# A change to a kernel

A Trainium2 kernel in raw Bass. Each change is traced through the code before it is run; then its result is given, and at the end why.

## The inputs

From the reference program:

~~~python
kernel_name = 'mk_decoder_preln_d1_seqx_r8_a9c4f9'
~~~

The reference program's inputs, by name, type and shape:

~~~text
x: float32 [32, 100, 256]
ctx_512: float32 [32, 1444, 64]
L0_attn_Wq: float32 [256, 256]
L0_attn_bq: float32 [256]
L0_attn_Wk: float32 [256, 256]
L0_attn_bk: float32 [256]
L0_attn_Wv: float32 [256, 256]
L0_attn_bv: float32 [256]
L0_attn_Wg: float32 [256, 256]
L0_attn_bg: float32 [256]
L0_attn_Wo: float32 [256, 256]
L0_attn_bo: float32 [256]
L0_attn_gn_w: float32 [256]
L0_attn_gn_b: float32 [256]
L0_attn_decay: float32 [16]
L0_xattn_Wq: float32 [2048, 256]
L0_xattn_w_kc_q: float32 [16, 128, 192]
L0_xattn_w_kc_kv: float32 [16, 128, 64]
L0_xattn_W_qr: float32 [16, 192, 64]
L0_xattn_W_kr: float32 [16, 64, 64]
L0_xattn_Wo: float32 [256, 2048]
L0_ffn_w1: float32 [704, 256]
L0_ffn_w2: float32 [704, 256]
L0_ffn_w3: float32 [256, 704]
~~~

## The kernel

This version passes the check below. Parts that the changes do not touch are left out, as marked.

~~~python
from contextlib import ExitStack
import numpy as np
import concourse.bass as bass
from concourse import mybir
F32 = mybir.dt.float32
F32R = mybir.dt.float32r
ALU = mybir.AluOpType
ACT = mybir.ActivationFunctionType
AX = mybir.AxisListType
B, S, E = 32, 100, 256
H, HD = 16, 16
L, DC = 1444, 64
K, DQ, R = 128, 192, 64
F = 704
P = 128
EC = E // P
GB = 4
NG = B // GB
GT = GB * S
EPS = 1e-5
class Signal:
    def __init__(self, ctx, nc, name, each, credit=0):
        self.sem = ctx.enter_context(nc.semaphore(name))
        self.each, self.credit = each, credit
    def at(self, k, count):
        return k * self.each + (count + self.credit)
class Transfer:
    def __init__(self, ctx, nc, name, credit=0, amount=16):
        self.sems = [ctx.enter_context(nc.semaphore(name + str(parity))) for parity in range(2)]
        self.credit, self.amount = credit, amount
    def done(self, k, parity):
        return k * (self.amount // 2) + (self.amount - self.amount // 2 * parity + self.credit)
def wait(eng, sem, value):
    if not (isinstance(value, int) and value <= 0):
        eng.wait_ge(sem, value)
class Ahead:
    def __init__(self, ctx, nc, name):
        self.ctx, self.nc, self.name, self.loads = ctx, nc, name, []
# ... lines 39 to 46 left out
    def wait(self, eng):
        eng.wait_ge(self.loaded, 16 * len(self.loads))
# ... lines 49 to 51 left out
        for parity in (1, 0):
            slot(i * 2 + (2 - parity), parity, True)
    slot(NG - 1, 1, False)
def is_first(k):
    return isinstance(k, int) and k == 0
def is_at(n, value):
    return isinstance(n, int) and n == value
# ... lines 59 to 61 left out
        for parity in (1, 0):
# ... lines 63 to 68 left out
        def sb(name, shape, dt=F32):
            return ctx.enter_context(nc.sbuf_tensor("a_" + name, shape, dt))
        def ps(name, shape):
            return ctx.enter_context(nc.psum_tensor("a_" + name, shape, F32))
        def sig(name, each, credit=0):
            return Signal(ctx, nc, "a_" + name, each, credit)
# ... lines 75 to 101 left out
        kT = sb("kT", [P, EC, GT])
# ... lines 103 to 105 left out
        qm = sb("qm", [P, EC, 8, GT])
# ... lines 107 to 109 left out
        den = sb("den", [S, GB, H])
# ... lines 111 to 125 left out
        ring = ps("ring", [P, 2, 512])
# ... lines 127 to 146 left out
        unit = sig("ring_unit_filled", 10, 10)
# ... lines 148 to 337 left out
            def normalise(k, parity, half):
                dve.wait_ge(row_rstd.sem, row_rstd.at(k, 1))
                dve.wait_ge(unit.sem, unit.at(k - 1, 2))
                for b in half:
                    dve.tensor_scalar(xn[:, b], x[:, parity, b], mv[:, b, 0:1], rstd[:, b:b + 1],
                                      ALU.subtract, ALU.mult).then_inc(xn_ready.sem, 1)
# ... lines 344 to 623 left out
HP = H // 2
# ... lines 625 to 632 left out
        def sb(name, shape, dt=F32):
            return ctx.enter_context(nc.sbuf_tensor("w_" + name, shape, dt))
# ... lines 635 to 639 left out
        bank = ctx.enter_context(nc.psum_tensor("w_bank", [P, 8, 512], F32))
        loaded, filled, copied = sem("loaded"), sem("filled"), sem("copied")
# ... lines 642 to 693 left out
def phase_queries(nc, d, t, ahead):
    wch, wcl, ac, cosq, sinq = (t[n] for n in ("wch", "wcl", "ac", "cosq", "sinq"))
    with ExitStack() as ctx:
        def sb(name, shape, dt=F32):
            return ctx.enter_context(nc.sbuf_tensor("q_" + name, shape, dt))
        def ps(name, shape):
            return ctx.enter_context(nc.psum_tensor("q_" + name, shape, F32))
        def sig(name, each, credit=0):
            return Signal(ctx, nc, "q_" + name, each, credit)
# ... lines 703 to 712 left out
        rot = sb("rot", [P, 4, 6, GT])
        mid = sb("mid", [P, 2, 2, GT])
# ... lines 715 to 720 left out
        krot = sb("krot", [LP, 2, LC, DC])
        kdiff = sb("kdiff", [LP, LC - 1, DC])
        cosk, sink = ahead[0].cosk, ahead[0].sink
        pT = ps("pT", [P, EC, 512])
        pq = ps("pq", [P, 4, 512])
# ... lines 726 to 736 left out
        xn_turned = sig("xn_turned", EC, EC)
# ... lines 738 to 746 stand in the diff
# ... lines 747 to 750 left out
        k_rotated = sig("k_rotated", 2 * GB)
# ... lines 752 to 757 stand in the diff
                sp.wait_ge(xn_ready.sem, xn_ready.at(k - 2, GB))
                src = d["x1"][bass.ds(k * GB, GB)].rearrange("b s e -> s b e")
                sp.dma_start(x[:, parity], src).then_inc(x_loaded.sems[parity], 16)
            def load_k(k, j):
                wait(sp, k_terms.sem, k_terms.at(k, 4 * (j - 1)))
                rows = d["ctx"][bass.ds(k * GB + j, 1)].rearrange("b l e -> (b l) e")
# ... lines 764 to 813 left out
        def _(pool):
            pool.memset(mhalf[:], -0.5).then_inc(constants.sem, 1)
            pool.wait_ge(constants.sem, 1)
            def rows_rstd(k):
# ... lines 818 to 829 stand in the diff
                pool.wait_ge(k_loaded[i % 2].sem, k_loaded[i % 2].at(k, 32 * (i // 2 + 1)))
                wait(pool, k_rotated.sem, k_rotated.at(k, 2 * i))
# ... lines 832 to 834 left out
                for to, frm in ((slice(0, half), slice(half, DC)), (slice(half, DC), slice(0, half))):
                    pool.tensor_tensor(kt2[:, :, to], kraw[:, i % 2, :, frm], sink[:, :, to],
                                       ALU.mult).then_inc(k_terms.sem, 1)
            def rope_sum(k, i):
                pool.wait_ge(k_terms.sem, k_terms.at(k, 4 * (i + 1)))
                wait(pool, k_stored[i % 2].sem, k_stored[i % 2].at(k, 32 * (i // 2)))
# ... lines 841 to 855 stand in the diff
            pool.wait_ge(midtab_loaded.sem, 16)
            ahead[0].wait(pool)
            for_groups(pool, slot)
        @block.scalar
        def _(act):
            act.sem_inc(mid_copied.sem, mid_copied.credit)
            def copy_high(k, parity):
                act.wait_ge(q_filled.sem, q_filled.at(k - 2, MC))
                for c in range(EC):
                    act.wait_ge(xn_turned.sem, xn_turned.at(k, c + 1))
# ... lines 866 to 876 stand in the diff
# ... lines 877 to 879 left out
                act.copy(qsh[:, buf, :, p % 2], pp[:, p % 2, 0:GT].rearrange("e (b s) -> e b s", b=GB)
# ... lines 881 to 887 stand in the diff
# ... lines 888 to 897 left out
        def _(dve):
# ... lines 899 to 910 left out
            def normalise(k, parity):
                dve.wait_ge(row_rstd.sem, row_rstd.at(k, 1))
                dve.wait_ge(xn_turned.sem, xn_turned.at(k - 1, EC))
                for b in range(GB):
                    dve.tensor_scalar(xn[:, b], x[:, parity, b], mv[:, b, 0:1], rstd[:, b:b + 1],
                                      ALU.subtract, ALU.mult).then_inc(xn_ready.sem, 1)
            def split_low(k, parity):
                dve.wait_ge(q_filled.sem, q_filled.at(k - 2, MC))
                for c in range(EC):
# ... lines 920 to 954 stand in the diff
# ... lines 955 to 964 left out
# ... lines 965 to 971 stand in the diff
        def _(pe):
# ... lines 973 to 975 left out
            def turn_xn(k):
                pe.wait_ge(xn_ready.sem, xn_ready.at(k, GB))
                pe.wait_ge(x_low.sem, x_low.at(k - 1, EC))
                for c in range(EC):
                    for b in range(GB):
                        mm = pe.transpose(pT[:, c, b * S:(b + 1) * S], xn[:, b, c * P:(c + 1) * P], ident[0:S, 0:S])
# ... lines 982 to 991 stand in the diff
                    mm = pe.matmul(pq[:, m % 4, 0:GT], w[:, kc, cols], xx[:, parity, kc],
# ... lines 993 to 1000 stand in the diff
                        mm = pe.matmul(pp[DC * side:DC * side + DC, p % 2, 0:GT], ac[:, 2 * p + side, j],
                                       rot[:, p % 4, 3 * side + j], start=j == 0, stop=j == 2)
# ... lines 1003 to 1026 left out
        rows = np.concatenate([e, (e + DQ // 2) % DQ, rest, (rest + DQ // 2) % DQ])
# ... lines 1028 to 1030 left out
    for side in range(2):
# ... lines 1032 to 1037 left out
    top, bottom = slice(0, DC), slice(DC, P)
    cosq, sinq = by_chunk(cos), by_chunk(turned)
# ... lines 1040 to 1046 left out
LC = 12
LP = -(-L // LC)
LFULL = L // LC
LREST = L - LFULL * LC
QROWS = H * S
HALF = QROWS // 2
MB = 7
MR = -(-HALF // MB)
BANK = HALF // 2
# ... lines 1056 to 1060 left out
def block_rows(r):
# ... lines 1062 to 1081 stand in the diff
    ahead.woT = ahead.tensor("woT", [K, H, E], d["xWoT"].rearrange("(h k) e -> k h e", k=K))
# ... lines 1083 to 1086 left out
def phase_cross_attention(nc, d, ahead):
    with ExitStack() as ctx:
        def sb(name, shape, dt=F32):
            return ctx.enter_context(nc.sbuf_tensor("x_" + name, shape, dt))
        def ps(name, shape):
            return ctx.enter_context(nc.psum_tensor("x_" + name, shape, F32))
        def sig(name, each, credit=0):
            return Signal(ctx, nc, "x_" + name, each, credit)
        def transfer(name, amount, credit=0):
            return Transfer(ctx, nc, "x_" + name, credit, amount)
# ... lines 1097 to 1101 left out
        kd = sb("kd", [LP, LC - 1, 2, DC])
        kv = sb("kv", [LP, 2, LC, DC])
# ... lines 1104 to 1110 stand in the diff
        negm = sb("negm", [MR, 2 * MB])
        mrow = sb("mrow", [2 * MB, MR], F32R)
# ... lines 1113 to 1115 left out
        ctxs = sb("ctxs", [P, 2, BANK])
        dens = sb("dens", [P, 2, BANK])
        few = sb("few", [S, H])
        rden = sb("rden", [P, 2, BANK])
        ctxn = sb("ctxn", [P, 2, BANK])
        xr = sb("xr", [S, 2, E])
        x2 = sb("x2", [S, 2, E])
# ... lines 1123 to 1139 stand in the diff
                return n + (2 if u[1] < 2 else 1) <= B - 1
# ... lines 1141 to 1154 stand in the diff
        kv_loaded = transfer("kv_loaded", 16)
        xr_loaded = transfer("xr_loaded", 16, 16)
# ... lines 1157 to 1159 left out
        dh_copied = sig("step_high_copied", 3, 3)
        max_ready = sig("maxima_ready", 1, 1)
# ... lines 1162 to 1165 left out
        rden_loaded = sig("inverses_loaded", 32, 32)
        ctx_normed = sig("context_normed", 2, 2)
# ... lines 1168 to 1170 left out
        acc_done = sig("sums_added", LC - 1, 3)
        ctx_saved = sig("context_saved", 1)
# ... lines 1173 to 1175 left out
        def in_turn(eng, slot):
# ... lines 1177 to 1183 left out
            slot(B - 1, 1)
        @block.sync
# ... lines 1186 to 1200 stand in the diff
            def load_kv(n, parity):
                wait(sp, av_done.sem, av_done.at(n - 1, 0))
                sp.dma_start(kv[:, parity].rearrange("p c e -> p (c e)"),
                             d["kr"][bass.ds(n, 1)].rearrange("b p e -> (b p) e")).then_inc(kv_loaded.sems[parity], 16)
# ... lines 1205 to 1234 stand in the diff
                    sp.dma_start(mq[DC * j:DC * j + 1, parity].bitcast(F32),
# ... lines 1236 to 1243 stand in the diff
                sp.dma_start(few[:], d["den"].rearrange("(a b) -> a b", b=H)).then_inc(den_loaded.sem, 16)
                sp.wait_ge(den_inverted.sem, den_inverted.at(n, 1))
                sp.dma_start(d["rden"].rearrange("(a b) -> a b", b=H), few[:]).then_inc(rden_stored.sem, 16)
                sp.wait_ge(rden_stored.sem, rden_stored.at(n, 16))
                for s in range(2):
                    sp.dma_start(rden[DC * s:DC * s + DC].rearrange("e j n -> e (j n)"),
                                 d["rden"][s * HALF:(s + 1) * HALF].unsqueeze(0).broadcast_to([DC, HALF])
# ... lines 1251 to 1279 stand in the diff
            slot(0, 0)
# ... lines 1281 to 1292 left out
        def _(pool):
# ... lines 1294 to 1297 left out
            pool.sem_inc(acc_done.sem, acc_done.credit)
# ... lines 1299 to 1309 stand in the diff
                    first = prob[0:rows, 0] if c == 1 else acc[0:rows, parity]
                    if c > 1:
# ... lines 1312 to 1323 stand in the diff
                    act.wait_ge(av_done.sem, av_done.at(n, c - 3))
                    act.wait_ge(acc_done.sem, acc_done.at(n, max(c - 4, 1) if c >= PR else c - 3))
                act.wait_ge(s_filled.sem, s_filled.at(n, 2 * c + u + 1))
# ... lines 1327 to 1346 stand in the diff
                act.copy(ctxs[:], pav[:, :, 0:BANK]).then_inc(ctx_saved.sem, 1)
# ... lines 1348 to 1357 stand in the diff
                        if not is_at(n, -1):
                            exponentials(n, c, u)
# ... lines 1360 to 1367 stand in the diff
                copy_keys(-2, i)
            in_turn(act, slot)
            save_context(B)
            for j in range(2):
                save_den(B, j)
        @block.vector
        def _(dve):
# ... lines 1375 to 1410 stand in the diff
                        if not made_at(n, u):
                            continue
                        if u[0] == "out":
                            output(n, parity)
# ... lines 1415 to 1433 stand in the diff
            dve.wait_ge(memset.sem, N_MEMSET)
# ... lines 1435 to 1449 stand in the diff
                for s in range(2):
# ... lines 1451 to 1456 left out
            def scores(n, parity, c, u):
                rows, a = rows_of(c), start_of(c)
                cols = slice(u * BANK, (u + 1) * BANK)
                halves = [slice(DC * j, DC * j + DC) for j in range(2)]
# ... lines 1461 to 1468 stand in the diff
                        mm = pe.matmul(psc[0:rows, u, j, 0:BANK], k[part, parity, a:a + rows], q[part, parity, cols],
# ... lines 1470 to 1490 left out
            def turn(bank, i, chunk):
                a = span[i][0]
                for c in range(4 * i, 4 * i + 4):
                    rows, b = rows_of(c), start_of(c) - a
                    mm = pe.transpose(ring[:, bank, b:b + rows],
# ... lines 1496 to 1507 stand in the diff
                        pe.wait_ge(kd_loaded.sem, kd_loaded.at(n + 1, 32))
# ... lines 1509 to 1515 stand in the diff
                                       start=True, stop=True)
                elif u[0] == "out":
                    for h in range(H // 2):
                        if h % 4 == 0:
                            wait(pe, ctx_normed.sem, ctx_normed.at(n - 1, h // 4 + 1))
# ... lines 1521 to 1540 stand in the diff
                        if u[0] == "scores":
# ... lines 1542 to 1566 left out
        last = np.zeros((1, LC, DC), np.float32)
# ... lines 1568 to 1582 left out
def phase_ffn(nc, d, ahead):
    with ExitStack() as ctx:
        def sb(name, shape, dt=F32):
            return ctx.enter_context(nc.sbuf_tensor("f_" + name, shape, dt))
        def ps(name, shape):
            return ctx.enter_context(nc.psum_tensor("f_" + name, shape, F32))
        def sig(name, each, credit=0):
            return Signal(ctx, nc, "f_" + name, each, credit)
# ... lines 1591 to 1597 left out
        part = sb("part", [P, 3, 24])
# ... lines 1599 to 1622 left out
        totals = sig("totals_filled", 0)
# ... lines 1624 to 1730 left out
            def normalise(k, parity):
                dve.wait_ge(row_rstd.sem, row_rstd.at(k, 1))
                dve.wait_ge(xn_turned.sem, xn_turned.at(k - 1, EC))
                for b in range(GB):
                    dve.tensor_scalar(xn[:, b], x[:, parity, b], mv[:, b, 0:1], rstd[:, b:b + 1],
                                      ALU.subtract, ALU.mult).then_inc(xn_ready.sem, 1)
# ... lines 1737 to 1892 left out
~~~

## The check

Each version is built for the chip and then run in the instruction-level simulator with its race detector on. The run must end, and the outputs must be finite and agree with the reference within bounds. A version can fail by a data race, a semaphore race, a deadlock, NaN or inf, wrong values, a read of memory that it has not written, or a refusal by the build. The simulator fills memory that was never written with NaN and refuses most reads of bytes that still belong to an earlier tile.

## Change 1, to the kernel above

~~~diff
--- before.py
+++ after.py
@@ -738,9 +738,9 @@
         x_high = sig("x_high_ready", EC)
         x_low = sig("x_low_ready", EC, EC)
         q_filled = sig("q_filled", MC, 2 * MC)
-        q_rotated = sig("q_outer_rotated", 2 * HP, 4)
-        mid_copied = sig("q_middle_copied", HP, 2)
-        mid_rotated = sig("q_middle_rotated", HP, 2)
+        q_rotated = sig("q_rotated", 5 * HP // 2, 5)
+        mid_copied = sig("q_middle_copied", HP // 2, 1)
+        mid_rotated = sig("q_middle_rotated", HP // 2, 1)
         p_filled = sig("q_absorbed", HP, 4)
         p_high = sig("q_absorbed_high", HP)
         p_copied = sig("q_absorbed_split", HP, 2)
@@ -752,6 +752,8 @@
         k_diffed = sig("k_diffed", GB)
         k_stored = [Signal(ctx, nc, f"q_k_stored{i}", 64) for i in range(2)]
         block = ctx.enter_context(nc.Block())
+        def rotations(p):
+            return p // 2 * 5 + p % 2 * 3
         @block.sync
         def _(sp):
             def load(k, parity):
@@ -818,12 +820,12 @@
                 pool.wait_ge(row_veps.sem, row_veps.at(k, 1))
                 pool.tensor_tensor(rstd[:], veps[:], mhalf[:], ALU.pow).then_inc(row_rstd.sem, 1)
             def rotate_middle(k, p):
-                pool.wait_ge(mid_copied.sem, mid_copied.at(k, p + 1))
+                pool.wait_ge(mid_copied.sem, mid_copied.at(k, p // 2 + 1))
                 pool.wait_ge(p_filled.sem, p_filled.at(k, p - 3))
                 for i, place in enumerate((2, 5)):
                     mul = pool.tensor_tensor(
                         rot[:, p % 4, place].rearrange("e (b s) -> e b s", b=GB),
-                        mid[:, p % 2, i].rearrange("e (b s) -> e b s", b=GB),
+                        mid[:, p // 2 % 2, i].rearrange("e (b s) -> e b s", b=GB),
                         midtab[:, i].unsqueeze(1).broadcast_to([P, GB, S]), ALU.mult)
                 mul.then_inc(mid_rotated.sem, 1)
             def rope_products(k, i):
@@ -841,15 +843,23 @@
                 wait(pool, k_diffed.sem, k_diffed.at(k, i - 1))
                 for part in (slice(0, LC // 2), slice(LC // 2, LC)):
                     pool.tensor_tensor(krot[:, i % 2, part], kt1[:, part], kt2[:, part], ALU.add).then_inc(k_rotated.sem, 1)
+            def key_steps(k, i):
+                pool.wait_ge(k_rotated.sem, k_rotated.at(k, 2 * i + 2))
+                wait(pool, k_stored[(i + 1) % 2].sem, k_stored[(i + 1) % 2].at(k, 32 * ((i + 1) // 2)))
+                for part in (slice(0, LC // 2), slice(LC // 2, LC - 1)):
+                    step = pool.tensor_tensor(kdiff[:, part], krot[:, i % 2, 1 + part.start:1 + part.stop],
+                                              krot[:, i % 2, part], ALU.subtract)
+                step.then_inc(k_diffed.sem, 1)
             def slot(k, parity, more):
                 for p in range(HP):
-                    rotate_middle(k, p)
-                    if p == 1 and more:
+                    if p == 2 and more:
                         rows_rstd(k + 1)
                     if p % 2 == 0:
                         rope_products(k, p // 2)
                     else:
+                        rotate_middle(k, p)
                         rope_sum(k, p // 2)
+                        key_steps(k, p // 2)
             pool.sem_inc(mid_rotated.sem, mid_rotated.credit)
             pool.memset(kraw[:], 0.0).then_inc(k_zeroed.sem, 1)
             rows_rstd(0)
@@ -866,11 +876,11 @@
                     act.copy(xh[:, parity, c], pT[:, c, 0:GT]).then_inc(x_high.sem, 1)
             def copy_middle(k, p):
                 m = 3 * p + 1
-                act.wait_ge(mid_rotated.sem, mid_rotated.at(k, p - 1))
+                act.wait_ge(mid_rotated.sem, mid_rotated.at(k, p // 2 - 1))
                 act.wait_ge(q_filled.sem, q_filled.at(k, m + 1))
                 for i in range(2):
                     for side in range(2):
-                        cp = act.copy(mid[DC * side:DC * side + DC, p % 2, i], pq[DC * i:DC * i + DC, m % 4, 0:GT])
+                        cp = act.copy(mid[DC * side:DC * side + DC, p // 2 % 2, i], pq[DC * i:DC * i + DC, m % 4, 0:GT])
                 cp.then_inc(mid_copied.sem, 1)
             def copy_absorbed(k, p):
                 buf = (p // 2) % 2
@@ -881,7 +891,8 @@
                          ).then_inc(p_high.sem, 1)
             def slot(k, parity, more):
                 for p in range(HP):
-                    copy_middle(k, p)
+                    if p % 2 == 1:
+                        copy_middle(k, p)
                     if p == 0 and not is_first(k):
                         copy_absorbed(k - 1, HP - 2)
                         copy_absorbed(k - 1, HP - 1)
@@ -920,35 +931,32 @@
                     dve.wait_ge(x_high.sem, x_high.at(k, c + 1))
                     dve.tensor_tensor(xl[:, parity, c], pT[:, c, 0:GT], xh[:, parity, c].bitcast(F32),
                                       ALU.subtract).then_inc(x_low.sem, 1)
-            def table(t, c):
-                return t[:, c].unsqueeze(1).broadcast_to([P, GB, S])
-            def rotate_outer(k, p):
+            def table(t, c, rows):
+                return t[rows, c].unsqueeze(1).broadcast_to([rows.stop - rows.start, GB, S])
+            def rotate(k, p):
+                full, top, bottom = slice(0, P), slice(0, DC), slice(DC, P)
+                steps = [(0, ((full, cosq, full, 0), (full, sinq, full, 1))),
+                         (1, ((top, cosq, top, 2), (top, sinq, bottom, 2), (bottom, cosq, top, 5), (bottom, sinq, bottom, 5))),
+                         (2, ((full, cosq, full, 3), (full, sinq, full, 4)))]
                 dve.wait_ge(p_filled.sem, p_filled.at(k, p - 3))
-                for c, first in ((0, 0), (2, 3)):
+                for c, ops in steps:
+                    if c == 1 and p % 2 == 1:
+                        continue
                     m = 3 * p + c
                     dve.wait_ge(q_filled.sem, q_filled.at(k, m + 1))
-                    for place, tab in ((first, cosq), (first + 1, sinq)):
+                    for rows, tab, to, place in ops:
                         mul = dve.tensor_tensor(
-                            rot[:, p % 4, place].rearrange("e (b s) -> e b s", b=GB),
-                            pq[:, m % 4, 0:GT].rearrange("e (b s) -> e b s", b=GB), table(tab, c), ALU.mult)
+                            rot[to, p % 4, place].rearrange("e (b s) -> e b s", b=GB),
+                            pq[rows, m % 4, 0:GT].rearrange("e (b s) -> e b s", b=GB), table(tab, c, rows), ALU.mult)
                     mul.then_inc(q_rotated.sem, 1)
             def low_absorbed(k, p):
                 buf = (p // 2) % 2
                 dve.wait_ge(p_high.sem, p_high.at(k, p + 1))
                 dve.tensor_tensor(qsl[:, buf, :, p % 2], pp[:, p % 2, 0:GT].rearrange("e (b s) -> e b s", b=GB),
                                   qsh[:, buf, :, p % 2].bitcast(F32), ALU.subtract).then_inc(p_copied.sem, 1)
-            def key_steps(k, i):
-                dve.wait_ge(k_rotated.sem, k_rotated.at(k, 2 * i + 2))
-                wait(dve, k_stored[(i + 1) % 2].sem, k_stored[(i + 1) % 2].at(k, 32 * ((i + 1) // 2)))
-                dve.tensor_tensor(kdiff[:], krot[:, i % 2, 1:LC], krot[:, i % 2, 0:LC - 1],
-                                  ALU.subtract).then_inc(k_diffed.sem, 1)
             def slot(k, parity, more):
                 for p in range(HP):
-                    rotate_outer(k, p)
-                    if p % 2 == 1 and p >= 3:
-                        key_steps(k, (p - 3) // 2)
-                    if p == 1 and not is_first(k):
-                        key_steps(k - 1, GB - 1)
+                    rotate(k, p)
                     if p == 0 and not is_first(k):
                         low_absorbed(k - 1, HP - 2)
                         low_absorbed(k - 1, HP - 1)
@@ -965,7 +973,6 @@
             normalise(0, 0)
             split_low(0, 0)
             for_groups(dve, slot)
-            key_steps(NG - 1, GB - 1)
             low_absorbed(NG - 1, HP - 2)
             low_absorbed(NG - 1, HP - 1)
         @block.tensor
@@ -982,10 +989,10 @@
                     mm.then_inc(xn_turned.sem, 1)
             def project(k, parity, m):
                 before, c = (m - 4) // 3, (m - 4) % 3
-                if c == 1:
-                    pe.wait_ge(mid_copied.sem, mid_copied.at(k, before + 1))
+                if c == 1 and before % 2 == 1:
+                    pe.wait_ge(mid_copied.sem, mid_copied.at(k, before // 2 + 1))
                 else:
-                    pe.wait_ge(q_rotated.sem, q_rotated.at(k, 2 * before + 1 + c // 2))
+                    pe.wait_ge(q_rotated.sem, q_rotated.at(k, rotations(before) + 1 + (c if before % 2 == 0 else c // 2)))
                 cols = slice(m * P, (m + 1) * P)
                 terms = [(w, xx, kc) for w, xx in ((wch, xh), (wch, xl), (wcl, xh)) for kc in range(EC)]
                 for n, (w, xx, kc) in enumerate(terms):
@@ -993,8 +1000,9 @@
                                    start=n == 0, stop=n == len(terms) - 1)
                 mm.then_inc(q_filled.sem, 1)
             def absorb(k, p):
-                pe.wait_ge(q_rotated.sem, q_rotated.at(k, 2 * p + 2))
-                pe.wait_ge(mid_rotated.sem, mid_rotated.at(k, p + 1))
+                pe.wait_ge(q_rotated.sem, q_rotated.at(k, rotations(p + 1)))
+                if p % 2 == 1:
+                    pe.wait_ge(mid_rotated.sem, mid_rotated.at(k, p // 2 + 1))
                 pe.wait_ge(p_copied.sem, p_copied.at(k, p - 1))
                 for j in range(3):
                     for side in range(2):
@@ -1062,20 +1070,54 @@
     return min(MR, HALF - r * MR)
 class Ring:
     def __init__(self, ctx, nc, name, units, first, last_units, last):
-        self.index = {u: n for n, u in enumerate(units)}
-        self.last_index = {u: n for n, u in enumerate(last_units)}
-        self.last = last
-        self.each = len(units) // 2
-        assert len(units) % 2 == 0 and len(first) % 2 == 0 and units[-len(first):] == first
-        self.credit = self.each - len(first) // 2
+        self.units, self.last, self.where, self.last_where = units, last, {}, {}
         self.filled = [ctx.enter_context(nc.semaphore(f"{name}_filled{i}")) for i in range(2)]
-        self.read = [ctx.enter_context(nc.semaphore(f"{name}_read{i}")) for i in range(2)]
-    def place(self, n, unit):
+        self.read = [ctx.enter_context(nc.semaphore(f"{name}_read{i}")) for i in range(3)]
+        self.banks, single = {}, 0
+        for u in units:
+            self.banks[u] = (0, 1) if u[0] == "max" else (single % 2,)
+            single += u[0] != "max"
+        self.each = self.count(units, self.where)
+        self.first = self.count(first, {})
+        self.count([u for n, u in last_units], self.last_where, last_units)
+    def reader(self, u):
+        return 2 if u[0] == "max" else self.banks[u][0]
+    def count(self, units, where, keys=None):
+        totals = {("filled", i): 0 for i in range(2)} | {("read", i): 0 for i in range(3)}
+        for n, u in enumerate(units):
+            for b in self.banks[u]:
+                totals["filled", b] += 1
+            totals["read", self.reader(u)] += 1
+            where[keys[n] if keys else u] = dict(totals)
+        return totals
+    def credit(self, what, i):
+        return self.each[what, i] - self.first[what, i]
+    def value(self, n, u, what, i):
+        each = self.each[what, i]
         if isinstance(n, int) and n >= self.last:
-            i = self.last_index[(n,) + unit]
-            return i % 2, (self.last + 2) * self.each + i // 2 + 1
-        i = self.index[unit]
-        return i % 2, n * self.each + (2 * self.each + i // 2 + 1)
+            return (self.last + 2) * each + self.last_where[n, u][what, i]
+        return n * each + (2 * each + self.where[u][what, i])
+    def fill(self, n, u):
+        return [(self.filled[b], self.value(n, u, "filled", b)) for b in self.banks[u]]
+    def release(self, n, u):
+        i = self.reader(u)
+        return self.read[i], self.value(n, u, "read", i)
+    def earlier(self, n, u):
+        found, seen = [], []
+        for b in self.banks[u]:
+            if isinstance(n, int) and n >= self.last:
+                keys = [(self.last - 1, v) for v in self.units] + list(self.last_where)
+                place = keys.index((n, u))
+                m, v = next(key for key in reversed(keys[:place]) if b in self.banks[key[1]])
+            else:
+                place = self.units.index(u)
+                before = [(0, v) for v in self.units[:place]]
+                back, v = next(key for key in reversed([(1, v) for v in self.units] + before) if b in self.banks[key[1]])
+                m = n - back
+            if v not in seen:
+                seen.append(v)
+                found.append(self.release(m, v))
+        return found
 def weights_for_cross(ctx, nc, d):
     ahead = Ahead(ctx, nc, "x")
     ahead.wkc = ahead.tensor("wkc", [K, H, DC], d["w_kc_kv"].rearrange("h k e -> k h e"))
@@ -1104,7 +1146,7 @@
         kh = sb("kh", [P, L], F32R)
         dh = sb("dh", [P, 2, L], F32R)
         dl = sb("dl", [P, 2, L], F32R)
-        qm = sb("qm", [P, HALF], F32R)
+        qm = sb("qm", [P, 2, HALF], F32R)
         qh = sb("qh", [P, 2, HALF], F32R)
         ql = sb("ql", [P, 2, HALF], F32R)
         mx = sb("mx", [MR, 2 * MB, 3])
@@ -1123,17 +1165,20 @@
         psc = ps("scores", [P, 2, 2, 512])
         pav = ps("context", [P, 2, 512])
         ring = ps("ring", [P, 2, 512])
-        pairs = iter([[("max", t, r, i) for t in range(2)] for r in range(MB) for i in range(3)])
-        order = [[("kT", 2), ("dT", 0), ("out",), ("dT", 1), ("dT", 2), ("context",), *next(pairs),
-                  ("scores", 0), ("scores", 1)]]
-        for c in range(1, LC):
-            last = c == LC - 1
-            order.append([*([] if last else next(pairs)), ("scores", 0), ("scores", 1),
-                          *([("mT",), ("kT", 0), ("kT", 1)] if last else next(pairs)), ("context",),
-                          *([("den", c - 4)] if c in (4, 5) else [])])
-        assert next(pairs, None) is None
-        is_unit = lambda u: u[0] not in ("scores", "context")
-        beside = [[u for u in own if is_unit(u)] for own in order]
+        maxima = iter([("max", r, i) for i in range(3) for r in range(MB)])
+        def largest(count):
+            return [next(maxima) for _ in range(count)]
+        order = []
+        for c in range(LC):
+            if c == 0:
+                own = [("out",), ("dT", 0), ("context",), *largest(1), ("scores", 0), *largest(1), ("scores", 1), *largest(1)]
+            else:
+                own = [*largest(0 if c in (1, 2, 3, 5) else 1), ("scores", 0), ("scores", 1), *largest(1), ("context",)]
+            own += {1: [("dT", 2)], 2: [("dT", 1), ("kT", 2)], 4: [("den", 0), ("den", 1)],
+                    LC - 1: [("mT",), ("kT", 0), ("kT", 1)]}.get(c, [])
+            order.append(own)
+        assert next(maxima, None) is None
+        beside = [[u for u in own if u[0] not in ("scores", "context")] for own in order]
         units = [u for own in beside for u in own]
         def made(n, u):
             if u[0] == "kT":
@@ -1141,14 +1186,22 @@
             return n <= B - 2 or u[0] in ("out", "den")
         def made_at(n, u):
             return made(n, u) if isinstance(n, int) else True
-        ends = [(n,) + u for n in (B - 2, B - 1) for u in units if made(n, u)]
-        ends += [(B, "out"), (B, "den", 0), (B, "den", 1), (B + 1, "out")]
+        ends = [(n, u) for n in (B - 2, B - 1) for u in units if made(n, u)]
+        ends += [(B, ("out",)), (B, ("den", 0)), (B, ("den", 1)), (B + 1, ("out",))]
         rg = Ring(ctx, nc, "x_ring", units, [("kT", 0), ("kT", 1)], ends, B - 2)
+        def wait_filled(eng, n, u):
+            for sem, value in rg.fill(n, u):
+                wait(eng, sem, value)
+        def wait_read(eng, n, u):
+            sem, value = rg.release(n, u)
+            wait(eng, sem, value)
+        def read_sem(u):
+            return rg.read[rg.reader(u)]
         memset = sig("memset", 0)
         onerow_set = sig("ones_row_set", 0)
         wco_filled = sig("wco_filled", 0)
         wco_copied = sig("wco_copied", 0)
-        qm_loaded = sig("qm_loaded", 32)
+        qm_loaded = transfer("qm_loaded", 32)
         q_loaded = transfer("q_loaded", 64)
         kr_loaded = sig("kr_loaded", 32)
         kd_loaded = sig("kd_loaded", 32)
@@ -1186,15 +1239,13 @@
         def _(sp):
             def load_kr(n):
                 if not is_at(n, 0):
-                    bank, value = rg.place(n - 2, ("dT", 0))
-                    wait(sp, rg.filled[bank], value)
+                    wait_filled(sp, n - 2, ("kT", 2))
                 rows = d["kr"][bass.ds(n, 1)].rearrange("b p (c e) -> (b p) c e", e=DC)
                 for side in range(2):
                     sp.dma_start(kr[:, :, side], rows).then_inc(kr_loaded.sem, 16)
             def load_kd(n):
                 if not is_at(n, 0):
-                    bank, value = rg.place(n - 2, ("dT", 2))
-                    wait(sp, rg.filled[bank], value)
+                    wait_filled(sp, n - 2, ("dT", 1))
                 rows = d["kd"][bass.ds(n, 1)].rearrange("b p (c e) -> (b p) c e", e=DC)
                 for side in range(2):
                     sp.dma_start(kd[:, :, side], rows).then_inc(kd_loaded.sem, 16)
@@ -1205,30 +1256,26 @@
             def load_half(t, name, n, j):
                 src = d[name][bass.ds(n, 1), :, :, j].rearrange("b e u n -> (b e) u n")
                 return sp.dma_start(t[DC * j:DC * j + DC].rearrange("e (u n) -> e u n", u=2).bitcast(F32), src)
-            def load_qm(n):
-                if not is_at(n, 0):
-                    bank, value = rg.place(n - 2, ("max", 1, MB - 1, 2))
-                    wait(sp, rg.filled[bank], value)
+            def load_qm(n, parity):
+                if isinstance(n, int) and n >= 2 or not isinstance(n, int):
+                    wait_read(sp, n - 3, ("max", MB - 1, 2))
                 for j in range(2):
-                    load_half(qm, "qh", n, j).then_inc(qm_loaded.sem, 16)
+                    load_half(qm[:, parity], "qh", n, j).then_inc(qm_loaded.sems[parity], 16)
             def load_q(n, parity):
                 wait(sp, s_filled.sem, s_filled.at(n - 1, 0))
                 for t, name in ((qh, "qh"), (ql, "ql")):
                     for j in range(2):
                         load_half(t[:, parity], name, n, j).then_inc(q_loaded.sems[parity], 16)
             def load_xr(n, parity):
-                bank, value = rg.place(n, ("out",))
-                wait(sp, rg.read[bank], value)
+                wait_read(sp, n, ("out",))
                 sp.dma_start(xr[:, parity], d["x1"][bass.ds(n, 1)].rearrange("b s e -> (b s) e")
                              ).then_inc(xr_loaded.sems[parity], 16)
             def store_x2(n, parity):
-                bank, value = rg.place(n + 2, ("out",))
-                sp.wait_ge(rg.read[bank], value)
+                wait_read(sp, n + 2, ("out",))
                 sp.dma_start(d["x2"][bass.ds(n, 1)].rearrange("b s e -> (b s) e"), x2[:, parity]
                              ).then_inc(x2_stored.sems[parity], 16)
             def load_m(n, parity):
-                bank, value = rg.place(n - 1, ("mT",))
-                sp.wait_ge(rg.read[bank], value)
+                wait_read(sp, n - 1, ("mT",))
                 sp.dma_start(d["m"][parity], mrow[:].bitcast(F32)).then_inc(m_stored.sems[parity], 16)
                 sp.wait_ge(m_stored.sems[parity], m_stored.done(n, parity))
                 for j in range(2):
@@ -1236,8 +1283,7 @@
                                  d["m"][parity, MB * j:MB * j + MB].rearrange("r m -> (r m)").unsqueeze(0)
                                  ).then_inc(m_loaded.sems[parity], 16)
             def invert(n):
-                bank, value = rg.place(n, ("den", 1))
-                sp.wait_ge(rg.read[bank], value)
+                wait_read(sp, n, ("den", 1))
                 sp.dma_start(d["den"].rearrange("(s n) -> s n", s=2), dens[0:DC + 1:DC].rearrange("s j n -> s (j n)")
                              ).then_inc(den_stored.sem, 16)
                 sp.wait_ge(den_stored.sem, den_stored.at(n, 16))
@@ -1251,29 +1297,26 @@
                                  ).then_inc(rden_loaded.sem, 16)
             def slot(n, parity):
                 last = is_at(n, B - 1)
+                further = not last and not is_at(n, B - 2)
                 if not last:
+                    load_q(n + 1, 1 - parity)
                     load_kv(n + 1, 1 - parity)
-                    load_q(n + 1, 1 - parity)
-                    if not is_at(n, B - 2):
-                        load_kr(n + 2)
                 if not is_at(n, -1):
                     load_xr(n, parity)
-                if isinstance(n, int) and n < 2:
-                    pass
-                else:
+                if not (isinstance(n, int) and n < 2):
                     store_x2(n - 2, parity)
-                if not last and not is_at(n, B - 2):
+                if further:
+                    load_qm(n + 2, parity)
                     load_kd(n + 2)
+                    load_kr(n + 2)
                 invert(n)
-                if not last and not is_at(n, B - 2):
-                    load_qm(n + 2)
                 if not last:
                     load_m(n + 1, 1 - parity)
             for parity in range(2):
                 sp.sem_inc(x2_stored.sems[parity], x2_stored.credit)
                 sp.sem_inc(xr_loaded.sems[parity], xr_loaded.credit)
             load_kr(0)
-            load_qm(0)
+            load_qm(0, 0)
             load_kd(0)
             sp.wait_ge(memset.sem, N_MEMSET)
             slot(-1, 1)
@@ -1299,11 +1342,17 @@
             pool.wait_ge(memset.sem, N_MEMSET)
             for j in range(2):
                 pool.memset(onerow[DC * j:DC * j + 1].bitcast(F32), 1.0).then_inc(onerow_set.sem, 1)
+            def normalise(n):
+                wait(pool, ctx_saved.sem, ctx_saved.at(n, 0))
+                pool.wait_ge(rden_loaded.sem, rden_loaded.at(n, 32))
+                wait_filled(pool, n, ("out",))
+                for j in range(2):
+                    pool.tensor_tensor(ctxn[:, j], ctxs[:, j], rden[:, j], ALU.mult).then_inc(ctx_normed.sem, 1)
             def slot(n, parity):
                 if is_at(n, -1):
+                    normalise(n)
                     return
-                bank, value = rg.place(n - 1, ("den", 1))
-                pool.wait_ge(rg.filled[bank], value)
+                wait_filled(pool, n - 1, ("den", 1))
                 for c in range(1, LC):
                     rows = rows_of(c)
                     pool.wait_ge(exp_done.sem, exp_done.at(n, 2 * c + 2))
@@ -1312,12 +1361,15 @@
                         pool.wait_ge(acc_done.sem, acc_done.at(n, c - 1))
                     pool.tensor_tensor(acc[0:rows, parity], first, prob[0:rows, c % PR],
                                        ALU.add).then_inc(acc_done.sem, 1)
+                    if c == 9:
+                        normalise(n)
             in_turn(pool, slot)
+            normalise(B)
         @block.scalar
         def _(act):
             act.sem_inc(exp_done.sem, exp_done.credit)
-            for bank in range(2):
-                act.sem_inc(rg.read[bank], rg.credit)
+            for i in range(3):
+                act.sem_inc(rg.read[i], rg.credit("read", i))
             def exponentials(n, c, u):
                 rows = rows_of(c)
                 if u == 0:
@@ -1327,20 +1379,20 @@
                 act.activation(prob[0:rows, c % PR, u * HALF:(u + 1) * HALF].rearrange("p (j s) -> p j s", j=2),
                                psc[0:rows, u, :, 0:BANK], ACT.Exp).then_inc(exp_done.sem, 1)
             def copy_keys(n, i):
-                bank, value = rg.place(n, ("kT", i))
-                act.wait_ge(rg.filled[bank], value)
+                u = ("kT", i)
+                wait_filled(act, n, u)
                 a, b = span[i]
-                act.copy(kh[:, a:b], ring[:, bank, 0:b - a]).then_inc(rg.read[bank], 1)
+                act.copy(kh[:, a:b], ring[:, rg.banks[u][0], 0:b - a]).then_inc(read_sem(u), 1)
             def copy_steps(n, parity, i):
-                bank, value = rg.place(n, ("dT", i))
-                act.wait_ge(rg.filled[bank], value)
+                u = ("dT", i)
+                wait_filled(act, n, u)
                 a, b = span[i]
-                act.copy(dh[:, parity, a:b], ring[:, bank, 0:b - a]).then_inc(dh_copied.sem, 1)
+                act.copy(dh[:, parity, a:b], ring[:, rg.banks[u][0], 0:b - a]).then_inc(dh_copied.sem, 1)
             def save_den(n, j):
                 wait(act, ctx_normed.sem, ctx_normed.at(n - 1, j + 1))
-                bank, value = rg.place(n, ("den", j))
-                act.wait_ge(rg.filled[bank], value)
-                act.copy(dens[:, j], ring[:, bank, 0:BANK]).then_inc(rg.read[bank], 1)
+                u = ("den", j)
+                wait_filled(act, n, u)
+                act.copy(dens[:, j], ring[:, rg.banks[u][0], 0:BANK]).then_inc(read_sem(u), 1)
             def save_context(n):
                 act.wait_ge(av_done.sem, av_done.at(n, 0))
                 act.wait_ge(ctx_normed.sem, ctx_normed.at(n - 1, 2))
@@ -1348,10 +1400,8 @@
             def slot(n, parity):
                 for c in range(LC):
                     if c == 0:
-                        if made_at(n, ("kT", 2)):
-                            copy_keys(n, 2)
-                            for i in range(3):
-                                copy_steps(n, 1 - parity, i)
+                        if made_at(n, ("dT", 0)):
+                            copy_steps(n, 1 - parity, 0)
                         if not is_at(n, -1) and not is_at(n, 0):
                             save_context(n)
                     for u in range(2):
@@ -1360,8 +1410,10 @@
                     for u in beside[c]:
                         if not made_at(n, u):
                             continue
-                        if u[0] == "kT" and u[1] < 2:
+                        if u[0] == "kT":
                             copy_keys(n, u[1])
+                        elif u[0] == "dT" and u[1] > 0:
+                            copy_steps(n, 1 - parity, u[1])
                         elif u[0] == "den":
                             save_den(n, u[1])
             for i in range(2):
@@ -1375,36 +1427,31 @@
             ahead.wait(dve)
             def low_steps(n, parity, i):
                 dve.wait_ge(dh_copied.sem, dh_copied.at(n, i + 1))
-                bank, value = rg.place(n, ("dT", i))
+                u = ("dT", i)
                 a, b = span[i]
-                dve.tensor_tensor(dl[:, parity, a:b], ring[:, bank, 0:b - a], dh[:, parity, a:b].bitcast(F32),
-                                  ALU.subtract).then_inc(rg.read[bank], 1)
+                dve.tensor_tensor(dl[:, parity, a:b], ring[:, rg.banks[u][0], 0:b - a], dh[:, parity, a:b].bitcast(F32),
+                                  ALU.subtract).then_inc(read_sem(u), 1)
             def invert(n):
                 dve.wait_ge(den_loaded.sem, den_loaded.at(n, 16))
                 dve.reciprocal(few[:], few[:]).then_inc(den_inverted.sem, 1)
-            def normalise(n, j):
-                wait(dve, ctx_saved.sem, ctx_saved.at(n, 0))
-                dve.wait_ge(rden_loaded.sem, rden_loaded.at(n, 32))
-                bank, value = rg.place(n, ("out",))
-                dve.wait_ge(rg.filled[bank], value)
-                dve.tensor_tensor(ctxn[:, j], ctxs[:, j], rden[:, j], ALU.mult).then_inc(ctx_normed.sem, 1)
             def output(n, parity):
-                bank, value = rg.place(n, ("out",))
-                dve.wait_ge(rg.filled[bank], value)
+                u = ("out",)
+                wait_filled(dve, n, u)
                 wait(dve, xr_loaded.sems[parity], xr_loaded.done(n - 2, parity))
                 wait(dve, x2_stored.sems[parity], x2_stored.done(n - 4, parity))
-                dve.tensor_tensor(x2[:, parity], ring[0:S, bank, 0:E], xr[:, parity],
-                                  ALU.add).then_inc(rg.read[bank], 1)
-            def maximum(n, t, r, i):
-                bank, value = rg.place(n, ("max", t, r, i))
-                dve.wait_ge(rg.filled[bank], value)
+                dve.tensor_tensor(x2[:, parity], ring[0:S, rg.banks[u][0], 0:E], xr[:, parity],
+                                  ALU.add).then_inc(read_sem(u), 1)
+            best = mx[:].rearrange("p (t r) i -> p t r i", t=2)
+            def maximum(n, r, i):
+                u = ("max", r, i)
+                wait_filled(dve, n, u)
                 a, b = span[i]
-                dve.tensor_reduce(mx[0:block_rows(r), t * MB + r, i:i + 1], ring[0:block_rows(r), bank, 0:b - a], AX.X,
-                                  ALU.max).then_inc(rg.read[bank], 1)
+                dve.tensor_reduce(best[0:block_rows(r), :, r, i], ring[0:block_rows(r), :, 0:b - a], AX.X,
+                                  ALU.max).then_inc(read_sem(u), 1)
             def turn_maxima(n):
-                bank, value = rg.place(n, ("mT",))
-                dve.wait_ge(rg.filled[bank], value)
-                dve.tensor_copy(mrow[:], ring[0:2 * MB, bank, 0:MR]).then_inc(rg.read[bank], 1)
+                u = ("mT",)
+                wait_filled(dve, n, u)
+                dve.tensor_copy(mrow[:], ring[0:2 * MB, rg.banks[u][0], 0:MR]).then_inc(read_sem(u), 1)
             def slot(n, parity):
                 for c in range(LC):
                     for u in beside[c]:
@@ -1415,19 +1462,13 @@
                         elif u[0] == "dT":
                             low_steps(n, 1 - parity, u[1])
                         elif u[0] == "max":
-                            maximum(n, u[1], u[2], u[3])
+                            maximum(n, u[1], u[2])
                         elif u[0] == "mT":
+                            wait_read(dve, n, ("max", MB - 1, 2))
+                            dve.tensor_reduce(negm[:], mx[:], AX.X, ALU.max, negate=True).then_inc(max_ready.sem, 1)
                             turn_maxima(n)
-                    if c == LC - 2 and not is_at(n, B - 1):
-                        for t in range(2):
-                            bank, value = rg.place(n, ("max", t, MB - 1, 2))
-                            dve.wait_ge(rg.read[bank], value)
-                        dve.tensor_reduce(negm[:], mx[:], AX.X, ALU.max, negate=True).then_inc(max_ready.sem, 1)
-                    if c == 7:
+                    if c == 6:
                         invert(n)
-                    if c == LC - 1:
-                        for j in range(2):
-                            normalise(n, j)
             for h in range(H // 2):
                 dve.wait_ge(wco_filled.sem, h + 1)
                 dve.tensor_copy(wco[:, h], ring[:, h % 2, 0:E]).then_inc(wco_copied.sem, 1)
@@ -1435,15 +1476,13 @@
             in_turn(dve, slot)
             output(B, 0)
             invert(B)
-            for j in range(2):
-                normalise(B, j)
             output(B + 1, 1)
         @block.tensor
         def _(pe):
             ahead.wait(pe)
             pe.sem_inc(av_done.sem, av_done.credit)
-            for bank in range(2):
-                pe.sem_inc(rg.filled[bank], rg.credit)
+            for i in range(2):
+                pe.sem_inc(rg.filled[i], rg.credit("filled", i))
             for i in range(H // 2):
                 wait(pe, wco_copied.sem, i - 1)
                 h = i // 4 * 4 + (0, 2, 1, 3)[i % 4]
@@ -1461,8 +1500,7 @@
                 pe.wait_ge(exp_done.sem, exp_done.at(n, 2 * c + u - 1))
                 if c == 0 and u == 0:
                     pe.wait_ge(q_loaded.sems[parity], q_loaded.done(n, parity))
-                    bank, value = rg.place(n - 1, ("dT", 2))
-                    pe.wait_ge(rg.read[bank], value)
+                    wait_read(pe, n - 1, ("dT", 1))
                 for k, q in ((dh, qh), (dl, qh), (dh, ql)):
                     last = c > 0 and q is ql
                     for j, part in enumerate(halves):
@@ -1496,12 +1534,13 @@
                                       chunk(rows, c), ident[0:rows, 0:rows])
                 return mm
             def make(n, parity, u):
-                bank, value = rg.place(n, u)
-                wait(pe, rg.read[bank], value - 1)
+                for sem, value in rg.earlier(n, u):
+                    wait(pe, sem, value)
+                banks = rg.banks[u]
+                bank = banks[0]
                 if u[0] == "kT":
-                    key = n + 2 if u[1] < 2 else n + 1
-                    if u[1] != 1:
-                        pe.wait_ge(kr_loaded.sem, kr_loaded.at(key, 32))
+                    if u[1] == 0:
+                        pe.wait_ge(kr_loaded.sem, kr_loaded.at(n + 2, 32))
                     mm = turn(bank, u[1], lambda rows, c: kr[0:rows, c].rearrange("p s e -> p (s e)"))
                 elif u[0] == "dT":
                     if u[1] == 0:
@@ -1509,7 +1548,8 @@
                     mm = turn(bank, u[1], lambda rows, c: (kr[0:rows, c] if c == 0 else kd[0:rows, c - 1]
                                                            ).rearrange("p s e -> p (s e)"))
                 elif u[0] == "den":
-                    wait(pe, acc_done.sem, acc_done.at(n, 0))
+                    if u[1] == 0:
+                        wait(pe, acc_done.sem, acc_done.at(n, 0))
                     for s in range(2):
                         cols = slice(s * HALF + u[1] * BANK, s * HALF + (u[1] + 1) * BANK)
                         mm = pe.matmul(ring[DC * s:DC * s + DC, bank, 0:BANK], ones[0:LP], acc[:, 1 - parity, cols],
@@ -1521,20 +1561,23 @@
                         mm = pe.matmul(ring[0:S, bank, 0:E], ctxn[:, h // 4, (h % 4) * S:(h % 4 + 1) * S],
                                        wco[:, h], start=h == 0, stop=h == H // 2 - 1)
                 elif u[0] == "max":
-                    t, r, i = u[1:]
-                    if r == 0 and i == 0 and t == 0:
-                        pe.wait_ge(qm_loaded.sem, qm_loaded.at(n + 1, 32))
-                        for k in range(3):
-                            kbank, kvalue = rg.place(n - 1 if k < 2 else n, ("kT", k))
-                            pe.wait_ge(rg.read[kbank], kvalue)
+                    r, i = u[1:]
+                    if r == 0:
+                        wait_read(pe, n - 1 if i < 2 else n, ("kT", i))
+                        if i == 0:
+                            pe.wait_ge(qm_loaded.sems[1 - parity], qm_loaded.done(n + 1, 1 - parity))
                     a, b = span[i]
-                    part = slice(DC * t, DC * t + DC)
-                    mm = pe.matmul(ring[0:block_rows(r), bank, 0:b - a], qm[part, r * MR:r * MR + block_rows(r)],
-                                   kh[part, a:b], start=True, stop=True)
+                    for t in range(2):
+                        part = slice(DC * t, DC * t + DC)
+                        mm = pe.matmul(ring[0:block_rows(r), t, 0:b - a],
+                                       qm[part, 1 - parity, r * MR:r * MR + block_rows(r)], kh[part, a:b],
+                                       start=True, stop=True)
+                        if t == 0:
+                            mm.then_inc(rg.filled[0], 1)
                 else:
                     pe.wait_ge(max_ready.sem, max_ready.at(n, 1))
                     mm = pe.transpose(ring[0:2 * MB, bank, 0:MR], negm[:], ident[0:MR, 0:MR])
-                mm.then_inc(rg.filled[bank], 1)
+                mm.then_inc(rg.filled[banks[-1]], 1)
             def slot(n, parity):
                 for c in range(LC):
                     for u in order[c]:
~~~

### Trace

1. Hunks in order.
- Query signals: `q_rotated` becomes 20 per group with credit 5 (HP=8); `mid_copied` and `mid_rotated` become 4 with credit 1; `rotations(p)` is new.
- Pool: `rotate_middle` runs at odd p only, on `mid[:, p // 2 % 2]`; `key_steps` moves here in two parts; `rows_rstd` moves to p == 2.
- Scalar: `copy_middle` runs at odd p.
- Vector: `rotate` also covers the middle chunk at even p; `key_steps` is gone.
- Tensor: `project` and `absorb` get new wait values.
- `Ring`: explicit bank sets, three read semaphores, `earlier`, `fill`, `release`.
- Cross attention: `qm` gets a parity; maxima become `("max", r, i)` over both banks; the unit order changes; loads wait on other units.
- Pool takes `normalise` for the context; scalar copies dT2 and dT1 later; vector reduces two halves at once; PE's `make` waits on `earlier`.

2. Do the `q_rotated` counts match? Each pair gives 3 + 2, so four pairs give 20. For m=0, before=-2 and c=2, so the count is -5+1+2=-2. That is 18 of the previous group, which is p=6, c=2, unit 20 = m-4+24. For m=1, before=-1 and c=0 give -2+1=-1, count 19, which is p=7, c=0. For m=3, c=2 gives count 0, the twentieth. For `absorb`, p=0 needs 3 and p=1 needs 5. All agree with `mul.then_inc(q_rotated.sem, 1)`, once per step.

3. Are `mid` and `rot` protected? The pair j=p//2 writes buffer j%2, last read for j-2, and waits for count j-1. For k=0, p=1 the value is -1+1=0, true at once, and buffer 0 is unused. `project` with before=-1, c=1 wants count 0, value 1, met by the credit. The new writes to `rot` places 2 and 5 by the vector engine come after `p_filled.at(k, p - 3)`, which releases slot p%4. Each new vector op has one PSUM input and one SBUF table on the same rows. The layout of `midtab` is in left-out lines, but `top`/`bottom` with cosine and sine mirrors the copies of `copy_middle`.

4. Is `kdiff` safe on Pool? Item i waits on `k_rotated` 2i+2, an explicit semaphore wait as Pool needs, and on the other parity's `k_stored` at 32*((i+1)//2). For i=1 that is 32 on store 0, covering item 0. Parts 0:6 and 6:11 cover LC-1=11. One increment follows the second part; every core reaches its second share after its first, so that completion covers both. The `k_diffed` wait in `rope_sum` still guards `krot`. The SP order of loads and stores is left out.

5. Ring banks. The single units in order are out 0, dT0 1, dT2 0, dT1 1, kT2 0, den0 1, den1 0, mT 1, kT0 0, kT1 1. Maxima take both. Their number is 3 at c=0, one each at c=1,2,3,5, and two each at the seven others: 3+4+14=21=3*MB, so the assertion holds.

6. Ring credits. `read[0]` counts out, dT2, kT2, den1, kT0: each=5. `first` holds kT0, so the credit is 4. After the key copies at n=-2 the value is 5. In slot -1, out raises it to 6 and dT2 should raise it to 7. `value(-1, dT2)` is -5+10+2=7, consistent.

7. Does every reader follow the new unit order? The orders are `{1: [("dT", 2)], 2: [("dT", 1), ("kT", 2)], ...}`. Scalar runs `copy_steps(n, 1 - parity, 0)` at c=0, then i=2 at c=1, then i=1 at c=2. Each increments `dh_copied` by one, so dT0 makes count 1, dT2 count 2, dT1 count 3.

The vector side keeps `dve.wait_ge(dh_copied.sem, dh_copied.at(n, i + 1))`. The signal is `sig("step_high_copied", 3, 3)`. For n=-1 the values are -3+i+1+3: 1 for dT0, 3 for dT2, 2 for dT1. Thus dT2 waits for a third copy, although its own is the second.

8. Can the third copy come without the vector engine's progress on dT2? The third is dT1, and scalar first waits for PE to fill it. PE's order after dT2 is, leaving out scores and context: ("max", 4, 0), then dT1 at c=2. `earlier(-1, ("max", 4, 0))` looks for the last user of each bank. Bank 1 gives ("max", 3, 0). Bank 0 gives dT2, so PE waits for `read[0]` >= 7.

That increment belongs to `low_steps` for dT2: `.then_inc(read_sem(u), 1)`. It sits behind the wait for `dh_copied` >= 3. So vector waits for scalar's dT1 copy, scalar waits for PE's dT1 fill, and PE waits for vector's dT2 release. `read[0]` stays at 6 and `dh_copied` at 2.

9. Could an initial increment open the loop? Slot -1 already has value 1 for its first copy, so the credit of 3 only shifts the base to zero at n=-1. The lines between the signals and `in_turn` are partly left out, but every printed `sem_inc` in this phase concerns another signal. An increment of 3 would have made the earlier vector wait for `dh` meaningless. Does `made_at` skip the units? For n=-1, `n <= B - 2` holds, so dT and max are made.

10. Remaining places. `qm` parity: tile n+2 waits for the last maximum of slot n-1, which used tile n of the same parity; that matches. `load_kr(n + 2)` waits for kT2 of slot n, the last use of `kr` n+1. `load_kd` waits for dT1, the last step unit made. The first wait in `scores` names dT1 as the last release, which fits the issue order and shows that `low_steps` alone kept the old order. `mx` output through `best` is two elements per row from two PSUM banks, one tensor input, which is legal for the vector engine. Context `normalise` on Pool uses SBUF only. `qm` grows by 3200 bytes per partition; the total cannot be formed from printed lines.

11. Weighing. The queries phase appears consistent. The cycle of step 8 arises in slot -1 of cross attention, on every schedule, because each of the three engines issues in its fixed order. No wrong data comes before it on the printed lines. The forecast is a deadlock over `dh_copied`, ring `read[0]` and the dT1 fill.

Verdict before the run: it deadlocks (chance of passing: 3 in 100).

### Result

The version deadlocked.

~~~text
DeadlockException: Deadlock detected!
simulate(): machine quiescent with 13 timeline(s) still parked — deadlock:
  Core 0: PE waits for ACT, ACT waits for PE.
  The program has branches, so an instruction said to be still to come may never run.
  Core 0: PE is stuck at I-8381 (EventSemaphore, just before kernel.py:1572): x_ring_read0 (Sem191) is 6 and must be >= 7. ACT I-6818 (TensorCopy, kernel.py:1385) would add 1, but comes 1 instruction after I-6816, where ACT is stuck; 32 more instructions would add to it.
  Core 0: ACT is stuck at I-6816 (TensorCopy, kernel.py:1390): x_ring_filled1 (Sem190) is 31 and must be >= 33. PE I-8383 (Matmult, kernel.
~~~

## Trying a fix

Steps 7 and 8 found this fault: PE needs x_ring_read0 at 7, the dT2 release in `low_steps`, and ACT needs x_ring_filled1 at 33, the dT1 fill; both end at the wait `dh_copied.at(n, i + 1)`. The message is cut after ACT's wait.

~~~diff
--- before.py
+++ after.py
@@ -1427,5 +1427,5 @@
             ahead.wait(dve)
             def low_steps(n, parity, i):
-                dve.wait_ge(dh_copied.sem, dh_copied.at(n, i + 1))
+                dve.wait_ge(dh_copied.sem, dh_copied.at(n, (1, 3, 2)[i]))
                 u = ("dT", i)
                 a, b = span[i]
~~~

The waits now follow the order dT0, dT2, dT1 with counts 1, 2, 3, so `read[0]` can reach 7 before PE fills ("max", 4, 0). No total changes, and `scores` still waits for dT1, the last release. The remaining risk is a fault later in cross attention that the deadlock hid, such as a race around Pool's `normalise`, the two-bank maxima or the `qm` halves; the printed waits appear to order these. Chance of passing: 77 in 100.

The patched version passed the check.

The run confirms the cure: with counts 1, 3 and 2 for dT0, dT1 and dT2, cross attention ends and its outputs agree with the reference. The two-bank maxima, the `qm` halves and Pool's `normalise`, named as risks, passed as well. The patched version was not run on a chip. The patch adds no order beyond each item's own copy, gives up no part of the change, and the printed lines show no other place to mend.

## Why change 1 failed

The rule is the code's own counting: a wait for item i at count i + 1 names that item's own increment only while the items are produced in index order. The passing kernel kept that with `for i in range(3)` around `copy_steps` at c=0.

The repair's `(1, 3, 2)[i]` also makes dT1 wait for its own copy: had only dT2's value been lowered to 2, dT1's old value 2 would be met by dT2's copy, and the subtraction could read `dh` too early (not run). In the failing version dT2's wait for 3 comes first on vector and hides this.

A chip would hang too, by the code (not run); the Trainium skill's page on debugging hangs lists unsatisfiable waits as a cause.

The trace in hindsight. The forecast was right, by the real cause: steps 7 and 8 hold, and step 8 gave `read[0]` its stuck and its needed value before the run. The printed part of the message names no vector wait; the copy it names as adding to `x_ring_read0`, line 1385, is scalar's kT2 copy after dT1, while the release PE needs, dT2's on vector, is read from the code. In step 10, the wait on dT1 in `scores` is not its first: the waits on `exp_done` and `q_loaded` stand before it, which changes nothing in the forecast. The message also settles step 6's credit arithmetic for `read[0]`, and step 9's view that no hidden increment opens the loop, which had rested partly on left-out lines. That the query phase lets the run reach cross attention, as steps 2 to 4 expected, is shown too; the patched version carries those lines unchanged. The order of SP's key loads and stores in step 4, and the space total in step 10, rested on lines left out; the patched version's pass is consistent with both.

To carry over. When a change reorders the producers behind one counting semaphore, recount every consumer whose wait value comes from an item's index, and check that the awaited increment does not itself depend on that consumer's release.
